# Ordering of the `x2` residual buffer between its readers and its rewrite in the vector engine's feed-forward side work

A Trainium2 kernel in raw Bass, reviewed for correctness before it was run.

## The reference

~~~python
import numpy as np
import jax
import jax.numpy as jnp
def _softmax(x, axis=-1):
    return jax.nn.softmax(x, axis=axis)
def _gelu(x):
    return jax.nn.gelu(x, approximate=True)
def _silu(x):
    return jax.nn.silu(x)
def _sigmoid(x):
    return jax.nn.sigmoid(x)
def _layernorm(x, axis=-1, eps=1e-05):
    m = jnp.mean(x, axis=axis, keepdims=True)
    v = jnp.var(x, axis=axis, keepdims=True)
    return (x - m) / jnp.sqrt(v + eps)
def _scatter_add(tgt, idx, src, axis=0):
    return tgt.at[idx].add(src)
def _segment_sum(src, seg, n):
    return jax.ops.segment_sum(src, seg, n)
kernel_name = 'mk_adaln_d1_jaxref_r8_ed7e6e'
def setup_inputs(seed: int=0):
    np.random.seed(seed)
    _w = jnp.asarray
    def _L0_attn_setup():
        import jax, jax.numpy as jnp
        import numpy as np
        D_MODEL = 128
        D_STATE = 16
        D_CONV = 4
        EXPAND = 2
        D_INNER = EXPAND * D_MODEL
        DT_RANK = (D_MODEL + 15) // 16
        BATCH = 2
        SEQ = 256
        EPS = 1e-05
        def _mamba_params(key, scale=0.02):
            ks = jax.random.split(key, 8)
            n = lambda k, s: jax.random.normal(k, s, jnp.float32) * scale
            return {'Win': n(ks[0], (2 * D_INNER, D_MODEL)), 'convw': n(ks[1], (D_INNER, 1, D_CONV)), 'convb': n(ks[2], (D_INNER,)), 'Wx': n(ks[3], (DT_RANK + 2 * D_STATE, D_INNER)), 'Wdt': n(ks[4], (D_INNER, DT_RANK)), 'bdt': n(ks[5], (D_INNER,)), 'Alog': jnp.log(jnp.tile(jnp.arange(1, D_STATE + 1, dtype=jnp.float32), (D_INNER, 1))), 'D': jnp.ones((D_INNER,), jnp.float32), 'Wout': n(ks[6], (D_MODEL, D_INNER))}
        def _mamba(x, Win, convw, convb, Wx, Wdt, bdt, Alog, Dp, Wout):
            B, L, _ = x.shape
            xz = jnp.einsum('bld,ed->ble', x, Win)
            u, z = jnp.split(xz, 2, axis=-1)
            uc = jnp.transpose(u, (0, 2, 1))
            uc = jnp.pad(uc, ((0, 0), (0, 0), (D_CONV - 1, 0)))
            uc = jax.lax.conv_general_dilated(uc, convw, (1,), 'VALID', feature_group_count=D_INNER)
            uc = uc + convb[None, :, None]
            u = jax.nn.silu(jnp.transpose(uc, (0, 2, 1)))
            xdbl = jnp.einsum('bld,ed->ble', u, Wx)
            dtr, Bm, Cm = jnp.split(xdbl, [DT_RANK, DT_RANK + D_STATE], axis=-1)
            dt = jax.nn.softplus(jnp.einsum('blr,dr->bld', dtr, Wdt) + bdt)
            A = -jnp.exp(Alog)
            def step(h, ins):
                dt_t, u_t, B_t, C_t = ins
                h = jnp.exp(dt_t[..., None] * A) * h + (dt_t * u_t)[..., None] * B_t[:, None, :]
                y_t = jnp.einsum('bdn,bn->bd', h, C_t)
                return (h, y_t)
            h0 = jnp.zeros((B, D_INNER, D_STATE), jnp.float32)
            xs = (jnp.moveaxis(dt, 1, 0), jnp.moveaxis(u, 1, 0), jnp.moveaxis(Bm, 1, 0), jnp.moveaxis(Cm, 1, 0))
            _, ys = jax.lax.scan(step, h0, xs)
            y = jnp.moveaxis(ys, 0, 1) + u * Dp
            y = y * jax.nn.silu(z)
            return jnp.einsum('bld,ed->ble', y, Wout)
        key = jax.random.key(seed)
        kx, kf, kb = jax.random.split(key, 3)
        inp = {'x': jax.random.normal(kx, (BATCH, SEQ, D_MODEL), jnp.float32), 'norm_g': jnp.ones((D_MODEL,), jnp.float32), 'norm_b': jnp.zeros((D_MODEL,), jnp.float32)}
        for pfx, k in (('f', kf), ('b', kb)):
            for name, v in _mamba_params(k).items():
                inp[f'{pfx}_{name}'] = v
        return inp
    _L0_attn_in = _L0_attn_setup()
    def _L0_ffn_setup():
        import jax, jax.numpy as jnp
        import numpy as np
        EXPERTS = 8
        TOP_K = 2
        def swiglu(x, w1, w2, w3):
            h = x @ w1
            return h * jax.nn.sigmoid(h) * (x @ w2) @ w3
        key = jax.random.key(seed)
        ks = jax.random.split(key, 9)
        B, S, D = (4, 256, 128)
        H = 2 * D
        s = 0.02
        x = jax.random.normal(ks[0], (B, S, D), dtype=jnp.float32)
        gate_w = jax.random.normal(ks[1], (D, EXPERTS), dtype=jnp.float32) * s
        ew1 = jax.random.normal(ks[2], (EXPERTS, D, H), dtype=jnp.float32) * s
        ew2 = jax.random.normal(ks[3], (EXPERTS, D, H), dtype=jnp.float32) * s
        ew3 = jax.random.normal(ks[4], (EXPERTS, H, D), dtype=jnp.float32) * s
        sw1 = jax.random.normal(ks[5], (D, H), dtype=jnp.float32) * s
        sw2 = jax.random.normal(ks[6], (D, H), dtype=jnp.float32) * s
        sw3 = jax.random.normal(ks[7], (H, D), dtype=jnp.float32) * s
        return {'x': x, 'gate_w': gate_w, 'ew1': ew1, 'ew2': ew2, 'ew3': ew3, 'sw1': sw1, 'sw2': sw2, 'sw3': sw3}
    _L0_ffn_in = _L0_ffn_setup()
    _L0_c = _w((lambda *s: np.random.randn(*s).astype(np.float32) * 0.05)(16, 128))
    _L0_wmod = _w((lambda *s: np.random.randn(*s).astype(np.float32) * 0.05)(128, 6 * 128) * 128 ** (-0.5))
    _d = {'L0_attn_x': _L0_attn_in['x'], 'L0_attn_norm_g': _L0_attn_in['norm_g'], 'L0_attn_norm_b': _L0_attn_in['norm_b'], 'L0_attn_f_Win': _L0_attn_in['f_Win'], 'L0_attn_f_convw': _L0_attn_in['f_convw'], 'L0_attn_f_convb': _L0_attn_in['f_convb'], 'L0_attn_f_Wx': _L0_attn_in['f_Wx'], 'L0_attn_f_Wdt': _L0_attn_in['f_Wdt'], 'L0_attn_f_bdt': _L0_attn_in['f_bdt'], 'L0_attn_f_Alog': _L0_attn_in['f_Alog'], 'L0_attn_f_D': _L0_attn_in['f_D'], 'L0_attn_f_Wout': _L0_attn_in['f_Wout'], 'L0_attn_b_Win': _L0_attn_in['b_Win'], 'L0_attn_b_convw': _L0_attn_in['b_convw'], 'L0_attn_b_convb': _L0_attn_in['b_convb'], 'L0_attn_b_Wx': _L0_attn_in['b_Wx'], 'L0_attn_b_Wdt': _L0_attn_in['b_Wdt'], 'L0_attn_b_bdt': _L0_attn_in['b_bdt'], 'L0_attn_b_Alog': _L0_attn_in['b_Alog'], 'L0_attn_b_D': _L0_attn_in['b_D'], 'L0_attn_b_Wout': _L0_attn_in['b_Wout'], 'L0_ffn_gate_w': _L0_ffn_in['gate_w'], 'L0_ffn_ew1': _L0_ffn_in['ew1'], 'L0_ffn_ew2': _L0_ffn_in['ew2'], 'L0_ffn_ew3': _L0_ffn_in['ew3'], 'L0_ffn_sw1': _L0_ffn_in['sw1'], 'L0_ffn_sw2': _L0_ffn_in['sw2'], 'L0_ffn_sw3': _L0_ffn_in['sw3'], 'L0_c': _L0_c, 'L0_wmod': _L0_wmod}
    _x0 = _d['L0_attn_x']
    _d['L0_attn_x'] = jax.random.normal(jax.random.fold_in(jax.random.key(seed), 1), (16, 512, 128), dtype=_x0.dtype)
    del _x0
    return _d
def reference(L0_attn_x, L0_attn_norm_g, L0_attn_norm_b, L0_attn_f_Win, L0_attn_f_convw, L0_attn_f_convb, L0_attn_f_Wx, L0_attn_f_Wdt, L0_attn_f_bdt, L0_attn_f_Alog, L0_attn_f_D, L0_attn_f_Wout, L0_attn_b_Win, L0_attn_b_convw, L0_attn_b_convb, L0_attn_b_Wx, L0_attn_b_Wdt, L0_attn_b_bdt, L0_attn_b_Alog, L0_attn_b_D, L0_attn_b_Wout, L0_ffn_gate_w, L0_ffn_ew1, L0_ffn_ew2, L0_ffn_ew3, L0_ffn_sw1, L0_ffn_sw2, L0_ffn_sw3, L0_c, L0_wmod):
    def _L0_attn_ref(x, norm_g, norm_b, f_Win, f_convw, f_convb, f_Wx, f_Wdt, f_bdt, f_Alog, f_D, f_Wout, b_Win, b_convw, b_convb, b_Wx, b_Wdt, b_bdt, b_Alog, b_D, b_Wout):
        import jax, jax.numpy as jnp
        import numpy as np
        D_MODEL = 128
        D_STATE = 16
        D_CONV = 4
        EXPAND = 2
        D_INNER = EXPAND * D_MODEL
        DT_RANK = (D_MODEL + 15) // 16
        BATCH = 2
        SEQ = 256
        EPS = 1e-05
        def _mamba_params(key, scale=0.02):
            ks = jax.random.split(key, 8)
            n = lambda k, s: jax.random.normal(k, s, jnp.float32) * scale
            return {'Win': n(ks[0], (2 * D_INNER, D_MODEL)), 'convw': n(ks[1], (D_INNER, 1, D_CONV)), 'convb': n(ks[2], (D_INNER,)), 'Wx': n(ks[3], (DT_RANK + 2 * D_STATE, D_INNER)), 'Wdt': n(ks[4], (D_INNER, DT_RANK)), 'bdt': n(ks[5], (D_INNER,)), 'Alog': jnp.log(jnp.tile(jnp.arange(1, D_STATE + 1, dtype=jnp.float32), (D_INNER, 1))), 'D': jnp.ones((D_INNER,), jnp.float32), 'Wout': n(ks[6], (D_MODEL, D_INNER))}
        def _mamba(x, Win, convw, convb, Wx, Wdt, bdt, Alog, Dp, Wout):
            B, L, _ = x.shape
            xz = jnp.einsum('bld,ed->ble', x, Win)
            u, z = jnp.split(xz, 2, axis=-1)
            uc = jnp.transpose(u, (0, 2, 1))
            uc = jnp.pad(uc, ((0, 0), (0, 0), (D_CONV - 1, 0)))
            uc = jax.lax.conv_general_dilated(uc, convw, (1,), 'VALID', feature_group_count=D_INNER)
            uc = uc + convb[None, :, None]
            u = jax.nn.silu(jnp.transpose(uc, (0, 2, 1)))
            xdbl = jnp.einsum('bld,ed->ble', u, Wx)
            dtr, Bm, Cm = jnp.split(xdbl, [DT_RANK, DT_RANK + D_STATE], axis=-1)
            dt = jax.nn.softplus(jnp.einsum('blr,dr->bld', dtr, Wdt) + bdt)
            A = -jnp.exp(Alog)
            def step(h, ins):
                dt_t, u_t, B_t, C_t = ins
                h = jnp.exp(dt_t[..., None] * A) * h + (dt_t * u_t)[..., None] * B_t[:, None, :]
                y_t = jnp.einsum('bdn,bn->bd', h, C_t)
                return (h, y_t)
            h0 = jnp.zeros((B, D_INNER, D_STATE), jnp.float32)
            xs = (jnp.moveaxis(dt, 1, 0), jnp.moveaxis(u, 1, 0), jnp.moveaxis(Bm, 1, 0), jnp.moveaxis(Cm, 1, 0))
            _, ys = jax.lax.scan(step, h0, xs)
            y = jnp.moveaxis(ys, 0, 1) + u * Dp
            y = y * jax.nn.silu(z)
            return jnp.einsum('bld,ed->ble', y, Wout)
        mu = jnp.mean(x, axis=-1, keepdims=True)
        var = jnp.var(x, axis=-1, keepdims=True)
        xn = (x - mu) * jax.lax.rsqrt(var + EPS) * norm_g + norm_b
        y_fwd = _mamba(xn, f_Win, f_convw, f_convb, f_Wx, f_Wdt, f_bdt, f_Alog, f_D, f_Wout)
        y_bwd = _mamba(jnp.flip(xn, axis=1), b_Win, b_convw, b_convb, b_Wx, b_Wdt, b_bdt, b_Alog, b_D, b_Wout)
        y_bwd = jnp.flip(y_bwd, axis=1)
        return x + y_fwd + y_bwd
    def _L0_ffn_ref(x, gate_w, ew1, ew2, ew3, sw1, sw2, sw3):
        import jax, jax.numpy as jnp
        import numpy as np
        EXPERTS = 8
        TOP_K = 2
        def swiglu(x, w1, w2, w3):
            h = x @ w1
            return h * jax.nn.sigmoid(h) * (x @ w2) @ w3
        B, S, D = x.shape
        gate_out = x @ gate_w
        top_v, top_i = jax.lax.top_k(gate_out, TOP_K)
        masked = jnp.full_like(gate_out, -1e+20)
        bi = jnp.arange(B)[:, None, None]
        si = jnp.arange(S)[None, :, None]
        masked = masked.at[bi, si, top_i].set(top_v)
        probs = jax.nn.softmax(masked, axis=-1)
        chosen = jnp.zeros_like(gate_out, dtype=bool).at[bi, si, top_i].set(True)
        w = jnp.where(chosen, probs, 0.0)
        def one_expert(w1, w2, w3, we):
            return swiglu(x, w1, w2, w3) * we[..., None]
        out = jax.vmap(one_expert, in_axes=(0, 0, 0, 2))(ew1, ew2, ew3, w).sum(0)
        out = out + swiglu(x, sw1, sw2, sw3)
        return out
    x = L0_attn_x
    mod = (_silu(L0_c) @ L0_wmod).reshape(L0_c.shape[0], 6, 1, -1)
    sa, ca, ga, sb, cb, gb = (mod[:, 0], mod[:, 1], mod[:, 2], mod[:, 3], mod[:, 4], mod[:, 5])
    ga = (2 * (ga >= 0) - 1) * jnp.maximum(jnp.abs(ga), 0.25)
    gb = (2 * (gb >= 0) - 1) * jnp.maximum(jnp.abs(gb), 0.25)
    h = _layernorm(x, axis=-1) * (1 + ca) + sa
    x = x + ga * _L0_attn_ref(h, L0_attn_norm_g, L0_attn_norm_b, L0_attn_f_Win, L0_attn_f_convw, L0_attn_f_convb, L0_attn_f_Wx, L0_attn_f_Wdt, L0_attn_f_bdt, L0_attn_f_Alog, L0_attn_f_D, L0_attn_f_Wout, L0_attn_b_Win, L0_attn_b_convw, L0_attn_b_convb, L0_attn_b_Wx, L0_attn_b_Wdt, L0_attn_b_bdt, L0_attn_b_Alog, L0_attn_b_D, L0_attn_b_Wout)
    h = _layernorm(x, axis=-1) * (1 + cb) + sb
    x = x + gb * _L0_ffn_ref(h, L0_ffn_gate_w, L0_ffn_ew1, L0_ffn_ew2, L0_ffn_ew3, L0_ffn_sw1, L0_ffn_sw2, L0_ffn_sw3)
    return x
_drawn_inputs = setup_inputs
def setup_inputs(seed=0):
    import zlib
    import numpy as np
    out = dict(_drawn_inputs(seed))
    spreads = {'L0_attn_norm_g': (1.0, 0.6),
     'L0_attn_norm_b': (0.0, 0.8),
     'L0_attn_f_D': (1.0, 0.6),
     'L0_attn_b_D': (1.0, 0.6)}
    factors = {'L0_attn_f_Win': 8.0,
     'L0_attn_f_convw': 8.0,
     'L0_attn_f_convb': 8.0,
     'L0_attn_f_Wx': 8.0,
     'L0_attn_f_bdt': 8.0,
     'L0_attn_f_Alog': 8.0,
     'L0_attn_f_Wout': 8.0,
     'L0_attn_b_Win': 8.0,
     'L0_attn_b_convw': 8.0,
     'L0_attn_b_convb': 8.0,
     'L0_attn_b_Wx': 8.0,
     'L0_attn_b_bdt': 8.0,
     'L0_attn_b_Alog': 8.0,
     'L0_attn_b_Wout': 8.0,
     'L0_ffn_gate_w': 8.0,
     'L0_ffn_ew1': 8.0,
     'L0_ffn_ew2': 8.0,
     'L0_ffn_ew3': 8.0,
     'L0_ffn_sw1': 8.0,
     'L0_ffn_sw2': 8.0,
     'L0_ffn_sw3': 8.0}
    for name, (base, spread) in spreads.items():
        noise = np.random.default_rng([zlib.crc32(name.encode()), seed]).standard_normal(out[name].shape)
        drawn = base * np.exp(spread * noise) if base else spread * noise
        out[name] = jnp.asarray(drawn.astype(out[name].dtype))
    for name, factor in factors.items():
        out[name] = (out[name] * factor).astype(out[name].dtype)
    return out
~~~

## The kernel before

This version failed with a data race:

~~~text
RaceCondition: Single-core race (core 0)
WRITE(x2) without proper synchronization with prior op READ(x2) which is DVE instruction #3245, but this WRITE is only synchronized with DVE instructions through #3244.
Prior Instruction I-18755 : DVE TensorTensor wait:S[out_d]>=224 out=[dt.float32@osb_set:[[512, 128], [1, 512]]] in=[dt.float32@F1_set:[[512, 128], [1, 512]], dt.float32@x2_set:[[512, 128], [1, 512]]] op=AluOpType.add  update:S[o_s]++1
Current Instruction I-18758 : DVE TensorTensor wait:S[hxK_s]>=16 out=[dt.float32@x2_set:[[512, 128], [1, 512]]] in=[dt.float32@F2_set:[[512, 128], [1, 512]], dt.float32@hxK_set:[[512, 128], [1, 512]]] op=AluOpType.add  update:S[F2_free]++1
~~~

Parts that the change does not touch are left out, as marked.

~~~python
import concourse.bass as bass
from concourse import mybir
from contextlib import ExitStack
NB, T, D = 16, 512, 128
P = 128
NT = T // P
E = 2 * D
NH = E // P
N = 16
R = 8
TAPS = 4
NX = 8
NE = NX + 1
HID = 2 * D
EPS = 1e-5
STEPS = 2 * N
PAD = TAPS - 1
KINDS = 6
U, XD, DT = 0, 2, 3
PREP = 5
PIECES = 1 + 2 * PREP + NH
POSTB, PROJ, H2T, GATE, DOWN = 0, 2, 3, 4, 5
FULLS, FREES = DOWN, DOWN + 3
PREP_SLOT = (19, 0)
U_AT, XD_AT, DT_AT, LN1P_AT = 0, 6, 7, 9
V_SLOT = (30, 12)
Z_SLOTS = {2: (1, 0), 3: (0, 1), 5: (1, 1)}
Z_AHEAD_SLOT = 31
ZS_SLOTS = {0: (0, 0), 3: (1, 0), 4: (0, 1), 6: (1, 1)}
STAT_SLOT, RSTD_SLOT, Z1_SLOT, H1_SLOT, STAT2_SLOT, RSTD2_SLOT, XNORM_SLOT, XN_SLOT = 29, 2, 3, 4, 10, 11, 12, 14
X_SLOT = 20
HX_SLOTS, WG_SLOT = (23, 31), 6
HALVE_SLOT = 13
POST_F_SLOT = 17
SKIP_SLOTS = (8, 12)
POSTB_SLOT, PROJ_SLOT, X2_SLOT, LN3_SLOT, H2T_SLOT, GATE_SLOT = 1, 3, 4, 4, 6, 7
UPS = 2 * NE
UP_SLOTS = [slot for slot in range(7, 30) if slot not in (9, 10, 20, 22, 28)]
DOWN_SLOTS = [10, 11, 15, 16, 17, 18, 21, 24, 25, 26, 27, 28, 28, 29, 29, 30, 31, 31]
ACTS = 6
ACT_LAG = 2
ORDER = [0, 1, NX] + list(range(2, NX))
APART = 2
SCALED = APART + 1
NS = NE - SCALED
PRODUCT_SLOTS = (14, 16)
TURN_SLOT = 10
ROWS_OUT_SLOT = 10
ROW_SLOTS = {0: 11, 1: 11, 2: 11, 3: 14, 4: 16, 5: 17, 6: 19, 7: 21}
XS_SLOTS = {14: 3, 16: 4, 18: 5, 21: 6, 24: 7, 26: 8}
ROWS = 3
FOLD_SLOT, FINAL_SLOT, OUT_SLOT = 0, 1, 2
# ... lines 53 to 67 left out
def adaln_mamba_moe(nc, t, out):
    f32, u32 = mybir.dt.float32, mybir.dt.uint32
    ALU, ACT = mybir.AluOpType, mybir.ActivationFunctionType
    ctx = ExitStack()
    with ctx:
        def sb(name, shape, dt=f32):
            return ctx.enter_context(nc.sbuf_tensor(name, shape, dt))
        def ps(name, shape):
            return ctx.enter_context(nc.psum_tensor(name, shape, f32))
        def sem(name):
            return ctx.enter_context(nc.semaphore(name))
# ... lines 79 to 184 left out
        bc_dram = nc.dram_tensor("bc_rows", (2, 2 * N, T), f32, kind="Internal").ap()
        w_dram = nc.dram_tensor("w_rows", (NX, T), f32, kind="Internal").ap()
        mod_dram = nc.dram_tensor("mod_table", (NB, KINDS * D), f32, kind="Internal").ap()
# ... lines 188 to 257 left out
        xs_s = sem("xs_s")
        o_s = sem("o_s")
        out_d = sem("out_d")
        GATES = 12
        GATE_D = 10
        LARGE, SMALL, FFN_LOADS = 16 * 5, 16 * 10, 16 * 7
        MOD_STEPS = 12
        CONSTS = 7
# ... lines 266 to 277 left out
        def _(sp):
# ... lines 279 to 408 left out
            def store(fb):
                sp.wait_ge(o_s, fb + 1)
                sp.dma_start(out[bass.ds(fb, 1)].rearrange("a (k p) d -> p (a k) d", p=P), osb[:, :, :])\
                    .then_inc(out_d, 16)
# ... lines 413 to 693 left out
            act_e.wait_ge(pP_full, xn_piece(0) + 1)
            s.activation(xnT[:, PAD:PAD + T], psP[:, :], ACT.Identity, scale=norm[:, 0:1], bias=norm[:, 1:2])\
                .then_inc(pP_free, 1)
            for d in range(2):
                s.activation(aneg[d][:, :, :], alog[d][:, :, :], ACT.Exp).then_inc(a_exp, 1)
            act_e.wait_ge(a_exp, 2)
            for d in range(2):
                s.activation(aneg[d][:, :, :], aneg[d][:, :, :], ACT.Copy, scale=-1.0).then_inc(halved, 1)
            act_e.wait_ge(halved, 4)
            first_u(F0[:, :], 0)
            first_u(F1[:, :], 1)
            act_e.wait_ge(pP_full, piece(0, XD) + 1)
            s.activation(xd[:, :], psA[0:R + 2 * N, 0:T], ACT.Copy).then_inc(pP_free, 1)
            first_dt(psA[:, T:2 * T], 0)
            first_exp(0)
            first_dt(psY[:, 0:T], 1)
            first_exp(1)
            ln1p(0, 0)
            exps(0, 0, 0, 0)
            first_z(F0[:, :], 0)
            first_z(F1[:, :], 1)
            act_e.wait_ge(const_ok, CONSTS)
            def body(b, scan, ffn, last):
                for slot in range(STEPS):
                    nxt = slot + 1
                    if slot == FOLD_SLOT and b >= 2:
                        fold(b - 2)
                    if slot == 0 and ffn:
                        keep_y(b - 1, 1)
                    if slot == N and scan:
                        keep_y(b, 0)
                    if ffn and slot == GATE_SLOT + 1:
                        act_e.wait_ge(gate_s, GATES * (b - 1) + GATE_D)
                        s.activation(ge[:, :], gd[:, :], ACT.Exp).then_inc(ge_s, 1)
                    if ffn:
                        expert_turns(b - 1, up_at(slot - 1))
                    if scan and nxt < STEPS:
                        exps(STEPS * b + nxt, b, nxt // N, nxt % N)
                    elif scan and not last:
                        exps(STEPS * b + nxt, b + 1, 0, 0)
                    if scan and not last and slot == PREP_SLOT[0] + LN1P_AT:
                        ln1p(b + 1, 0)
                    if scan and slot == PREP_SLOT[1] + LN1P_AT:
                        ln1p(b, 1)
                    if scan:
                        if slot == X2_SLOT + 2:
                            wait(act_e, F2_free, FREES * (b - 1) + PROJ + 1)
                            act_e.wait_ge(hx_s, 2 * b + 2)
                            s.activation(hxK[:, :, :], hx[:, :, :], ACT.Copy).then_inc(hxK_s, 1)
                    if ffn:
                        ffn_side(b - 1, slot)
                    if scan:
                        side(b, slot, True, None if last else b + 1)
                    if b == 0 and slot == HALVE_SLOT:
                        halve_w3()
            passes(act_e, body)
            fold(NB - 1)
        @block.vector
        def _(dve):
            w = nc.vector
            w.memset(xnT[:, 0:PAD], 0.0).then_inc(const_ok, 1)
            w.memset(xnT[:, PAD + T:], 0.0).then_inc(const_ok, 1)
            dve.wait_ge(c_step, 1)
            w.scalar_tensor_tensor(c_silu, c_th, 1.0, c_nat[:, :], ALU.add, ALU.mult).then_inc(c_step, 1)
            def mod_rows(kinds):
                for k in kinds:
                    src = (F0, F1)[k // 4][0:NB, (k % 4) * D:(k % 4) * D + D]
                    w.tensor_scalar(mod[:, k, :], src, 0.5, 1.0 if k % 3 == 1 else 0.0, ALU.mult, ALU.add)\
                        .then_inc(mod_v, 1)
            def gate_rows():
                dve.wait_ge(mod_v, KINDS)
                gates = mod[:, 2:6:3, :]
                w.tensor_scalar(gsgn[:, :, :], gates, 0.0, 2.0, ALU.is_ge, ALU.mult).then_inc(mod_v, 1)
                w.scalar_tensor_tensor(gabs[:, :, :], gates, -1.0, gates, ALU.mult, ALU.max).then_inc(mod_v, 1)
                dve.wait_ge(mod_v, KINDS + 2)
                w.tensor_scalar(gabs[:, :, :], gabs[:, :, :], 0.25, None, ALU.max).then_inc(mod_v, 1)
                w.tensor_scalar(gsgn[:, :, :], gsgn[:, :, :], -1.0, None, ALU.add).then_inc(mod_v, 1)
                dve.wait_ge(mod_v, KINDS + 4)
                for k in range(2):
                    w.tensor_tensor(mod[:, 2 + 3 * k, :], gsgn[:, k, :], gabs[:, k, :], ALU.mult).then_inc(mod_v, 1)
            def taps(d):
                dve.wait_ge(w_in[d], LARGE)
                for half in range(NH):
                    for j in range(TAPS):
                        w.tensor_scalar(win_tap[d][:, half, j, :], win_nat[d][:, half, :],
                                        convw[d][:, half, j:j + 1], None, ALU.mult).then_inc(taps_ok, 1)
            def diagonals():
                dve.wait_ge(ident_ok, 2)
                dve.wait_ge(small_in, SMALL)
                for d in range(2):
                    for half in range(NH):
                        w.tensor_scalar(diag[:, d, half, :], ident[:, :], skip[d][:, half:half + 1], None, ALU.mult)\
                            .then_inc(diag_ok, 1)
            def scan(step, d, n):
                order = slice(None) if d == 0 else slice(None, None, -1)
                dve.wait_ge(bt_s, step + 1)
                for half in range(NH):
                    dve.wait_ge(a_s, NH * step + half + 1)
                    ah = psA[:, half * T:half * T + T][:, order]
                    w.tensor_tensor_scan(ah, ah, bt[:, n % 2, half, :][:, order], 0.0, ALU.mult, ALU.add)\
                        .then_inc(h_s, 1)
            def read_out(step, b, d, n, half):
                if half == 0:
                    wait(dve, y_s, step - 1)
                    if n % 2 == 0:
                        dve.wait_ge(cb_in[n // 2 % 2], 128 * b + 64 * d + 16 * (n // 4) + 16)
                dve.wait_ge(h_s, NH * step + half + 1)
                w.tensor_tensor(g_[:, n % 2, half, :], psA[:, half * T:half * T + T], cb[:, n // 2 % 2, n % 2, :],
                                ALU.mult).then_inc(g_s, 1)
            def statistics(x_, st_, stat_, sig, q):
                for i in range(NT):
                    w.bn_stats(st_[:, i, :], x_[:, i, :]).then_inc(sig, 1)
                dve.wait_ge(sig, q + NT)
                w.memset(stat_[:, :, 4], 0.0)
                for i in range(NT):
                    w.bn_aggr(stat_[:, i, 0:2], st_[:, i, :]).then_inc(sig, 1)
            def first_statistics(b):
                dve.wait_ge(x_in, 16 * b + 16)
                wait(dve, zA, 8 * b)
                statistics(x[b % 2], st, stat, lnA, 16 * b)
            def norms(b, slot):
                if slot == STAT2_SLOT:
                    dve.wait_ge(h1_s, 2 * b + 2)
                    statistics(z1, st, stat, lnA, 16 * b + 8)
            def silu(b, d, half):
                dve.wait_ge(th_s, 4 * b + 2 * d + half + 1)
                if d == 0:
                    dve.wait_ge(y_s, STEPS * (b - 1) + SKIP_SLOTS[half] + 1)
                else:
                    wait(dve, F2_full, FULLS * (b - 1) + POSTB + half + 1)
                w.scalar_tensor_tensor(u[d][:, half, :], th[:, half, :], 1.0, psP[:, :], ALU.add, ALU.mult)\
                    .then_inc(pP_free, 1)
            def finish_z(b, d, half):
                dve.wait_ge(zt_s, z_order(b, d, half) + 1)
                w.scalar_tensor_tensor(zs[d][:, half, :], th[:, 2 + half, :], 1.0, (F0, F1)[half][:, :],
                                       ALU.add, ALU.mult).then_inc(z_free, 1)
            def prep(b, d, k):
                if k - U_AT in (2, 5):
                    silu(b, d, (k - U_AT - 2) // 3)
            def gate_y(b, d, half):
                if d == 0:
                    dve.wait_ge(pP_full, post_piece(b, half) + 1)
                    wait(dve, F2_full, FULLS * (b - 1) + PROJ + 1)
                    src, sig = psP, pP_free
                else:
                    dve.wait_ge(F2_full, FULLS * b + POSTB + half + 1)
                    src, sig = F2, F2_free
                dve.wait_ge(z_free, 4 * b + 4)
                w.tensor_tensor(yg[d][:, half, :], src[:, :], zs[d][:, half, :], ALU.mult).then_inc(sig, 1)
            def gate(fb):
                q = GATES * fb
                topf = F2[:, 2 * NT * NX:2 * NT * NX + 2 * NT].rearrange("p (k c) -> p k c", c=2)
                topv = F2[:, 4 * NT * NX:4 * NT * NX + NT]
                dve.wait_ge(F2_full, FULLS * fb + GATE + 1)
                for i in range(NT):
                    w.max(top[:, i, :], F2[:, i * NX:(i + 1) * NX]).then_inc(gate_s, 1)
                dve.wait_ge(gate_s, q + 4)
                w.tensor_copy(topv, top[:, :, 1]).then_inc(gate_s, 1)
                for i in range(NT):
                    w.max_index(topi[:, i, :], top[:, i, :], F2[:, i * NX:(i + 1) * NX]).then_inc(gate_s, 1)
                dve.wait_ge(gate_s, q + 5)
                wait(dve, ge_s, fb)
                w.tensor_tensor(gd[:, :], topv, top[:, :, 0], ALU.subtract).then_inc(gate_s, 1)
                dve.wait_ge(gate_s, q + 9)
                w.tensor_copy(topf, topi[:, :, 0:2]).then_inc(gate_s, 1)
                dve.wait_ge(gate_s, q + 11)
                wait(dve, wts_s, 3 * fb)
                for j in range(2):
                    w.tensor_tensor(hot[:, j, :, :], iota8[:, :].unsqueeze(1).broadcast_to([P, NT, NX]),
                                    topf[:, :, j:j + 1].broadcast_to([P, NT, NX]), ALU.is_equal)\
                        .then_inc(F2_free if j else gate_s, 1)
            def gate_weights(fb):
                dve.wait_ge(gw_s, 3 * fb + 1)
                w.reciprocal(gw[:, 0, :], gs[:, :]).then_inc(gw_s, 1)
            def expert_silu(fb, slot):
                k = up_at(slot - 1)
                if k is not None:
                    at = UPS * fb + k
                    dve.wait_ge(tf_s, at + 1)
                    wait(dve, act_s, at - 1)
                    w.scalar_tensor_tensor(pf[:, k % 2, :], tf[:, k % 2, :], 1.0, F0[:, :],
                                           ALU.add, ALU.mult).then_inc(pf_s, 1)
            def product(fb, p):
                n = NX * fb + p
                dve.wait_ge(down_s, UPS * fb + 2 * p + 2)
                dve.wait_ge(wB_in[n % ROWS], 16 * (n // ROWS) + 16)
                wait(dve, fin_s, fb)
                w.scalar_tensor_tensor(apart[:, p, :], F2[:, :], modC[:, 2:3], wB[:, n % ROWS, :],
                                       ALU.mult, ALU.mult).then_inc(F2_free, 1)
            def output(fb):
                dve.wait_ge(fin_s, fb + 1)
                wait(dve, out_d, 16 * fb)
                w.tensor_tensor(osb[:, :, :], F1[:, :].rearrange("p (k c) -> p k c", c=D), x2[:, :, :], ALU.add)\
                    .then_inc(o_s, 1)
            def ffn_side(fb, slot):
                if slot - POSTB_SLOT in (0, 1):
                    gate_y(fb, 1, slot - POSTB_SLOT)
                if slot == X2_SLOT:
                    dve.wait_ge(F2_full, FULLS * fb + PROJ + 1)
                    dve.wait_ge(hxK_s, fb + 1)
                    w.tensor_tensor(x2[:, :, :], F2[:, :].rearrange("p (k c) -> p k c", c=D), hxK[:, :, :], ALU.add)\
                        .then_inc(F2_free, 1)
                if slot == LN3_SLOT:
                    dve.wait_ge(F2_free, FREES * fb + PROJ + 1)
                    wait(dve, rstdF_s, 4 * fb)
                    statistics(x2, stF, statF, lnF, 8 * fb)
                if slot == GATE_SLOT:
                    gate(fb)
                if slot == GATE_SLOT + 1:
                    gate_weights(fb)
                if slot in PRODUCT_SLOTS:
                    product(fb, PRODUCT_SLOTS.index(slot))
            def side(b, slot, prep_b, prep_f, post_f):
                if prep_f is not None:
                    norms(prep_f, slot)
                    if slot == STAT_SLOT and prep_f + 1 < NB:
                        first_statistics(prep_f + 1)
                    prep(prep_f, 0, slot - PREP_SLOT[0])
                if prep_b:
                    prep(b, 1, slot - PREP_SLOT[1])
                    if slot in ZS_SLOTS and (b > 0 or ZS_SLOTS[slot][0] == 1):
                        finish_z(b, *ZS_SLOTS[slot])
            def first_u(bank, half):
                dve.wait_ge(th_s, half + 1)
                w.scalar_tensor_tensor(u[0][:, half, :], th[:, half, :], 1.0, bank, ALU.add, ALU.mult)\
                    .then_inc(pP_free, 1)
            def first_dt(bank, half):
                dve.wait_ge(sp_s, 2 * half + 1)
                w.tensor_scalar(xb[:, half, :], bank, bdt[0][:, half:half + 1], 0.0, ALU.add, ALU.max)\
                    .then_inc(pP_free, 1)
            def first_z(bank, half):
                dve.wait_ge(zt_s, half + 1)
                w.scalar_tensor_tensor(zs[0][:, half, :], th[:, 2 + half, :], 1.0, bank, ALU.add, ALU.mult)\
                    .then_inc(z_free, 1)
            first_statistics(0)
            dve.wait_ge(mod_mm, 1)
            mod_rows((0, 1))
            taps(0)
            dve.wait_ge(mod_mm, 2)
            mod_rows((2, 3, 4, 5))
            taps(1)
            dve.wait_ge(zA, 4)
            dve.wait_ge(modA_in, 16)
            w.tensor_tensor(xn[:, :, :], z1[:, :, :], modA[:, 1, :].unsqueeze(1).broadcast_to([P, NT, D]), ALU.mult)\
                .then_inc(h1_s, 1)
            dve.wait_ge(h1_s, 1)
            w.tensor_tensor(z1[:, :, :], xn[:, :, :], modA[:, 0, :].unsqueeze(1).broadcast_to([P, NT, D]), ALU.add)\
                .then_inc(h1_s, 1)
            norms(0, STAT2_SLOT)
            gate_rows()
            diagonals()
            first_u(F0[:, :], 0)
            first_u(F1[:, :], 1)
            first_dt(psA[:, T:2 * T], 0)
            first_dt(psY[:, 0:T], 1)
            first_statistics(1)
            dve.wait_ge(sp_s, 5)
            dve.wait_ge(pP_free, piece(0, DT, 1) + 1)
            w.tensor_tensor(dt_[0][:, :, :], xb[:, :, :], ab[:, :, :], ALU.add).then_inc(dt_s, 1)
            dve.wait_ge(dt_s, 1)
            w.tensor_tensor(v[0][:, :, :], u[0][:, :, :], dt_[0][:, :, :], ALU.mult).then_inc(v_s, 1)
            dve.wait_ge(v_s, 1)
            dve.wait_ge(bb_in[0], 16)
            w.tensor_tensor(bt[:, 0, :, :], v[0][:, :, :], bb[:, 0, 0, :].unsqueeze(1).broadcast_to([P, NH, T]),
                            ALU.mult).then_inc(bt_s, 1)
            dve.wait_ge(const_ok, CONSTS)
            def body(b, scan_, ffn, last):
                for slot in range(STEPS):
                    step = STEPS * b + slot
                    if scan_:
                        scan(step, slot // N, slot % N)
                        read_out(step, b, slot // N, slot % N, 0)
                    if b == 0 and slot == 0:
                        first_z(F0[:, :], 0)
                        first_z(F1[:, :], 1)
                    if ffn:
                        expert_silu(b - 1, slot)
                    if scan_:
                        read_out(step, b, slot // N, slot % N, 1)
                    if scan_:
                        side(b, slot, True, None if last else b + 1, True)
                    if ffn:
                        ffn_side(b - 1, slot)
                    if slot == OUT_SLOT and b >= 2:
                        output(b - 2)
                    if scan_ and slot - POST_F_SLOT in (0, 1):
                        gate_y(b, 0, slot - POST_F_SLOT)
            passes(dve, body)
            output(NB - 1)
        @block.tensor
        def _(pe):
            m = nc.tensor
            pe.wait_ge(ident_ok, 2)
            pe.wait_ge(c_step, 2)
            m.transpose(F0[:, 0:NB], c_silu, ident[0:NB, 0:NB]).then_inc(c_step, 1)
            pe.wait_ge(c_step, 4)
            pe.wait_ge(wmod_in, 16)
            m.matmul(F0[0:NB, :], cT[:, :], wmod[:, 0:T], start=True, stop=True).then_inc(mod_mm, 1)
            m.matmul(F1[0:NB, 0:2 * D], cT[:, :], wmod[:, T:KINDS * D], start=True, stop=True).then_inc(mod_mm, 1)
            def weights_in(d, tap_banks, z, dt_out):
                pe.wait_ge(taps_ok, NH * TAPS * (d + 1))
                pe.wait_ge(w_in[d], LARGE)
                for half in range(NH):
                    for j in range(TAPS):
                        m.transpose(tap_banks[half][:, j * P:j * P + P], win_tap[d][:, half, j, :], ident[:, :])
                    m.transpose(z[:, half * P:half * P + P], win_nat[d][:, NH + half, :], ident[:, :])
                    k = R + 2 * N
                    m.transpose(z[:, (2 + half) * P:(2 + half) * P + k], wx_nat[d][:, half * P:half * P + P],
                                ident[0:k, 0:k])
                    m.transpose(dt_out[0:R, half * P:(1 + half) * P], wdt_nat[d][:, half, :], ident[:, :])
                    last = m.transpose(dt_out[:, (2 + half) * P:(3 + half) * P], wout_nat[d][:, half * P:half * P + P],
                                       ident[:, :])
                last.then_inc(wt_tr, 1)
            weights_in(0, (psA[:, 0:T], psA[:, T:2 * T]), psY[:, 0:T], psY[:, T:2 * T])
            pe.wait_ge(mod_v, KINDS)
            weights_in(1, (F0[:, :], F1[:, :]), psP, F2)
            def sum_y(step, kept, n):
                if n == 0:
                    wait(pe, acc_s, kept)
                for half in range(NH):
                    pe.wait_ge(g_s, NH * step + half + 1)
                    for i in range(NT):
                        last = m.matmul(psY[:, half * T + i * P:half * T + i * P + P],
                                        g_[:, n % 2, half, i * P:i * P + P], ident[:, :], is_transpose=True,
                                        start=(n == 0 and i == 0), stop=(n == N - 1),
                                        skip_group_check=True)
                last.then_inc(y_s, 1)
            def prep(b, d, k):
                def open_piece(kind, half=0):
                    wait(pe, pP_free, PIECES * b + piece(d, kind, half))
                if k - U_AT in (0, 1, 3, 4):
                    half, late = divmod(k - U_AT, 3)
                    if not late:
                        open_piece(U, half)
                    for j in (2, 3) if late else (0, 1):
                        lo = j if d == 0 else 2 * PAD - j
                        last = m.matmul(psP[:, :], wcT[d][:, half, j, :], xnT[:, lo:lo + T],
                                        start=(j == 0), stop=(j == TAPS - 1))
                    if late:
                        last.then_inc(pP_full, 1)
                    return
                if k == XD_AT:
                    open_piece(XD)
                    for half in range(NH):
                        last = m.matmul(psP[0:R + 2 * N, :], wxT[d][:, half, :], u[d][:, half, :],
                                        start=(half == 0), stop=(half == NH - 1))
                    last.then_inc(pP_full, 1)
                if k - DT_AT in (0, 1):
                    open_piece(DT, k - DT_AT)
                    m.matmul(psP[:, :], wdtT[d][:, k - DT_AT, :], xd[0:R, :], start=True, stop=True).then_inc(pP_full, 1)
            def project_z(b, d, half):
                if (d, half) == (0, 0):
                    pe.wait_ge(z_free, 4 * b)
                    wait(pe, pf_s, UPS * (b - 1))
                elif (d, half) == (0, 1):
                    pe.wait_ge(z_free, 4 * b)
                    wait(pe, F1_free, UPS * (b - 1))
                    wait(pe, o_s, b - 1)
                else:
                    pe.wait_ge(z_free, z_order(b, 0, half) + 1)
                m.matmul((F0, F1)[half][:, :], wzT[d][:, half, :], xnT[:, PAD:PAD + T], start=True, stop=True)\
                    .then_inc(z_full, 1)
            def skip(d, half):
                for i in range(NT):
                    m.matmul(psY[:, half * T + i * P:half * T + i * P + P], u[d][:, half, i * P:i * P + P],
                             diag[:, d, half, :], start=False, stop=False, skip_group_check=True)
            def turn(bank, d, half, opened):
                for i in range(NT):
                    last = m.matmul(bank[:, i * P:i * P + P], acc[d][:, half, i, :], ident[:, :], is_transpose=True,
                                    start=not opened, stop=(not opened or i == NT - 1))
                return last
            def final_turn(fb, slot):
                if slot == FINAL_SLOT - 1:
                    pe.wait_ge(F1_free, UPS * fb + UPS)
                    pe.wait_ge(F2_free, FREES * fb + DOWN + APART)
                    for p in range(APART):
                        for i in range(NT):
                            m.matmul(F1[:, i * P:i * P + P], apart[:, p, i * P:i * P + P], ident[:, :],
                                     is_transpose=True, start=(p == 0 and i == 0), stop=False, skip_group_check=True)
                if slot == FINAL_SLOT:
                    pe.wait_ge(F2_free, FREES * fb + FREES)
                    for i in range(NT):
                        last = m.matmul(F1[:, i * P:i * P + P], foT[:, i * P:i * P + P], ident[:, :],
                                        is_transpose=True, start=False, stop=True, skip_group_check=True)
                    last.then_inc(fin_s, 1)
            def side(b, slot, prep_b, prep_f, post_f):
                if post_f and slot in (POST_F_SLOT, POST_F_SLOT + 1):
                    half = slot - POST_F_SLOT
                    pe.wait_ge(acc_s, 4 * b + 2)
                    wait(pe, pP_free, post_piece(b, half))
                    turn(psP, 0, half, False).then_inc(pP_full, 1)
                if post_f and slot in SKIP_SLOTS:
                    skip(0, SKIP_SLOTS.index(slot))
                if prep_f is not None:
                    if slot == XN_SLOT:
                        pe.wait_ge(zA, 8 * prep_f + 8)
                        wait(pe, pP_free, xn_piece(prep_f))
                        for i in range(NT):
                            last = m.transpose(psP[:, i * P:i * P + P], xn[:, i, :], ident[:, :])
                        last.then_inc(pP_full, 1)
                    prep(prep_f, 0, slot - PREP_SLOT[0])
# ... lines 1095 to 1214 left out
_NAMES = {
# ... lines 1216 to 1219 left out
_DIR = ["Win", "convw", "convb", "Wx", "Wdt", "bdt", "Alog", "D", "Wout"]
def kernel(**inputs):
# ... lines 1222 to 1227 left out
    def given(name):
        arr = _np.ascontiguousarray(inputs[name])
        arrays[f"in_{name}"] = arr
        return nc.dram_tensor(f"in_{name}", arr.shape, _mybir.dt.from_np(arr.dtype), kind="ExternalInput").ap()
# ... lines 1232 to 1234 left out
    out = nc.dram_tensor("out_x", (NB, T, D), _mybir.dt.float32, kind="ExternalOutput").ap()
# ... lines 1236 to 1239 left out
~~~

## The change

The kernel pipelines sixteen batch elements: each pass runs the scan for `b`, the feed-forward work for `b - 1`, and the fold and output of `b - 2`. `x2` has a single buffer. `output(fb - 1)` must therefore finish reading it before the next feed-forward stage writes the residual sum for `fb`. The change makes the vector engine wait on the output counter `o_s` before that write, so the order is stated explicitly and does not depend on other work in between.

~~~diff
--- before.py
+++ after.py
@@ -890,8 +890,9 @@
                     gate_y(fb, 1, slot - POSTB_SLOT)
                 if slot == X2_SLOT:
                     dve.wait_ge(F2_full, FULLS * fb + PROJ + 1)
                     dve.wait_ge(hxK_s, fb + 1)
+                    wait(dve, o_s, fb)
                     w.tensor_tensor(x2[:, :, :], F2[:, :].rearrange("p (k c) -> p k c", c=D), hxK[:, :, :], ALU.add)\
                         .then_inc(F2_free, 1)
                 if slot == LN3_SLOT:
                     dve.wait_ge(F2_free, FREES * fb + PROJ + 1)
~~~

## The check

The check is the build for the chip, then a run in the instruction-level simulator with its race detector on. The run must end, and the outputs must be finite and agree with the reference within bounds. The ways it can end:

A. it passes
B. a data race: two accesses to the same memory (SBUF, PSUM or DRAM) that nothing orders, a PSUM bank conflict among them
C. a semaphore race: a wait that different increments can meet, or an increment or clear that is not ordered with a wait and can change what the wait sees
D. deadlock or hang: instructions wait on each other for ever, whether the build finds the cycle, the simulator stops, or the run times out
E. NaN or inf turns up in an output or on the way
F. wrong values: finite, but they differ from the reference by more than the check allows
G. a read of memory that was never written or still holds another tile's data, or an access out of bounds
H. the build refuses the kernel: no space, an operand or instruction that the hardware rules do not allow, or a check of the builder such as low-precision accumulation
I. the chip stops the program with an error

## The review, before the run

**The reported hazard.** In pass `b`, `output(b - 2)` runs at `OUT_SLOT` = 2 and `ffn_side(b - 1, 4)` rewrites `x2`. With `fb = b - 1`, the reader is `output(fb - 1)`. It is the `fb`-th `output` call, so its `.then_inc(o_s, 1)` brings `o_s` to `fb`. The added `wait(dve, o_s, fb)` asks for exactly that value.

In the report, `out_d >= 224` = 16·14 identifies `output(14)`, and `hxK_s >= 16` identifies `fb` = 15. The new wait is therefore `o_s >= 15`, which only the completion of `output(14)` supplies. One less would not cover it; one more would hang.

**Why it surfaced only at the end.** Passes 2 to 15 run `scan` and `read_out` at slots 3 and 4. Their waits on `h_s`, which DVE itself increments, cover the earlier read. Pass 16 has no scan, and `expert_silu` has no work before slot 8, because `UP_SLOTS` starts at 7. Nothing stood between the read and the write. The Trainium skill's page "VectorE: DVE Perf Modes" says program order and the pipeline drain are not a data fence on this engine, so a semaphore is the right tool.

**Deadlock.** `output(fb - 1)` is issued two slots earlier on the same queue. Its own waits, `fin_s >= fb` and `out_d >= 16 * (fb - 1)`, are unchanged and need nothing from the later `x2` write. At `fb` = 0 the target is 0, already met. Safe.

**Semaphore use.** In the shown code only `output` increments `o_s`, and nothing shown clears it. SP's `sp.wait_ge(o_s, fb + 1)` and PE's `wait(pe, o_s, b - 1)` still see the same counts.

**Other hazards exposed in pass 16**, where incidental waits have gone:
- `x2` write to `statistics`: `dve.wait_ge(F2_free, FREES * fb + PROJ + 1)` is 123, after two `gate_y` increments and this one. Safe.
- `stF`: `bn_stats` to `bn_aggr` is covered by `dve.wait_ge(sig, q + NT)`. The previous `bn_aggr` reads were in pass 15 before much waited work. `statF` has `rstdF_s`.
- `gate`: four `max`, one copy, four `max_index`, the subtract, the `topf` copy and `hot` j=0 make 12 = `GATES`. Waits at q+4, q+5, q+9 and q+11 cover each dependent step.
- `pf`: two buffers, with `act_s >= at - 1` releasing the one written at `at - 2`.
- `apart`: `fin_s >= fb` covers PE's previous reads. `wB` has its own load wait.
- `hxK`: ACT writes it in pass 15 and waits for `x2(14)` through `F2_free`. Pass 16 does not rewrite it.
- `osb`: `output(15)` waits `out_d >= 240`, so store 14 has landed.
- `F1`: `project_z` carries PE's visible `o_s` wait and is scan work, absent from pass 16. The first up projection still follows `x2`, its normalisation and H2T, so it descends from a DVE increment later than `output(14)`. The new wait strengthens that chain.

**Shapes, memory and numerics.** No operand, address, dtype or arithmetic changes. `x2`, `F2` and `hxK` are [128, 512] fp32 as before, and no buffer is added. The earlier run reached the final pass without a NaN stop or a bad read, but it never reached the final comparison.

**Least trusted place.** The rest of pass 16 and the tail on ACT, GpSimd and SP: `ffn_side`, `expert_turns`, `fold(15)` and the row loads are left out. A second ordering there that depended on scan waits would be the same kind of fault, and the detector stopped before reaching it. Every comparable DVE dependency that is visible has its own wait, so a second gap is possible but not indicated.

Chances: A 0.74, B 0.15, C 0.02, D 0.02, E 0.01, F 0.04, G 0.01, H 0.01, I 0.00.

Forecast: A.

## The result

The version passed the check. It also gave the right result on a Trainium2 chip.

## Why

**The pair in the report.** `output(fb)` waits `wait(dve, out_d, 16 * fb)`, so `out_d]>=224` marks the read as `output(14)`. The write waits `dve.wait_ge(hxK_s, fb + 1)`, so `hxK_s]>=16` marks it as the `x2` write of `fb` = 15. Both belong to pass 16: the read comes at `OUT_SLOT` = 2, the write at `X2_SLOT` = 4.

**What was missing.** The write was synchronised "through #3244" and the read is #3245, so the gap was one instruction. In code order the DVE instruction just before `output(14)` is the second `gate_y(15, 1, 1)` at slot 2, because `ffn_side` is called ahead of `output`. That fits a chain from `gate_y`'s increment of `F2_free`, through the projection on PE, to `F2_full`. The projection lines are left out, so this chain is an inference.

**Why passes 2 to 15 were clean.** There, slots 3 and 4 hold `scan` and `read_out` before the `x2` write. `read_out` waits `dve.wait_ge(h_s, NH * step + half + 1)`. DVE's own scan raises `h_s`, after `output` in the queue, so that wait covers `output` too. Pass 16 has no scan. `UP_SLOTS` begins at 7, so `expert_silu` should have no work before slot 8.

**Why the new wait closes it.** `output(fb - 1)` is the `fb`-th `output`, and its `.then_inc(o_s, 1)` takes `o_s` to `fb`. In the shown code nothing else increments `o_s`. For `fb` = 15, `wait(dve, o_s, fb)` asks for 15, a value that only the completion of `output(14)` supplies.

**Why it cannot hang.** `output(fb - 1)` comes first in the same queue, two slots ahead of the wait. Its own waits, on `fin_s` and `out_d`, are unchanged and need nothing from the later write. At `fb` = 0 the target is 0.

**Slips that would have broken it (not run).**
- A target of `fb - 1` would be 14 in pass 16. `output(13)` already gives that, so the same race would remain.
- A target of `fb + 1` would stall at `fb` = 0. The waiter is the `x2` write in pass 1, and the holder is `output(0)` in pass 2, later in the same queue. DVE would wait for an instruction behind itself.
- The same wait placed after the `tensor_tensor` would not hold back that write, so the race would remain.

**The rest of the last pass.** The earlier run stopped at slot 4 of pass 16, so it said nothing about later work there. In the shown code several later DVE steps have their own waits: `dve.wait_ge(F2_free, FREES * fb + PROJ + 1)` is 123 before the statistics, the `gate_s` waits in `gate` stand at q+4, q+5, q+9 and q+11 of twelve increments, and `output(15)` waits `out_d` at 240. The passing run settles this for the left-out lines as well, as far as the detector and the comparison reach.

**Numbers.** The diff changes no operand, address or arithmetic. The pass and the correct chip result show the values hold.

**Not settled.** No run shows whether the earlier version's values would have been wrong, nor which left-out line produced the "through #3244".

## On a chip

The version was right on a Trainium2 chip, so little is left open for this kernel beyond other timings and inputs than that run had. The Trainium skill's page "VectorE: DVE Perf Modes" measures stale data for an unsynchronised same-engine read after write; the hazard here was a write after a read, and whether the earlier version would have gone wrong on the chip was not run.

## The review in hindsight

The review was right. The deciding step was turning the two wait values in the report into trips: "`out_d >= 224` = 16·14 identifies `output(14)`, and `hxK_s >= 16` identifies `fb` = 15". From that it derived that the new wait must ask for 15 and that one less would not cover the read.

It also explained why only the last pass was exposed, and then searched that same pass for other dependencies that had leaned on scan waits. That was the right search, since the detector had stopped there.

One sentence needs reading with care: "Nothing stood between the read and the write." It holds for DVE work in the shown code. The waits on `F2_full` and `hxK_s` did stand ahead of the write, but the report says the write was synchronised only through #3244, one instruction short of the read. In code order #3244 is the second `gate_y`.

## What to carry to other kernels

When a single buffer is read and later rewritten by the same engine, look for a wait that names the reader's completion, since unrelated waits in between can supply the order by accident. Check the first and last trips of a software pipeline separately: a stage that drops out takes its waits with it, as the scan did here. When a wait is added, count the increment that meets it. If the waiter's own queue supplies it, confirm that it comes earlier there; if another queue does, check that it does not itself depend on work behind the wait. When a race report stops a run late, read the rest of that trip for the same gap.
